# A change to a kernel

A Trainium2 kernel in Tile for eight cores. Each change is traced through the code before it is run; then its result is given, and at the end why.

## The reference

~~~python
import numpy as np
import jax
import jax.numpy as jnp
def _softmax(x, axis=-1):
    return jax.nn.softmax(x, axis=axis)
def _gelu(x):
    return jax.nn.gelu(x, approximate=True)
def _silu(x):
    return jax.nn.silu(x)
def _sigmoid(x):
    return jax.nn.sigmoid(x)
def _layernorm(x, axis=-1, eps=1e-05):
    m = jnp.mean(x, axis=axis, keepdims=True)
    v = jnp.var(x, axis=axis, keepdims=True)
    return (x - m) / jnp.sqrt(v + eps)
def _scatter_add(tgt, idx, src, axis=0):
    return tgt.at[idx].add(src)
def _segment_sum(src, seg, n):
    return jax.ops.segment_sum(src, seg, n)
kernel_name = 'mk_adaln_d1_jaxref_r8_9bf67d'
def setup_float32(seed: int=0):
    np.random.seed(seed)
    _w = jnp.asarray
    def _L0_attn_setup():
        import jax, jax.numpy as jnp
        import numpy as np
        DMODEL = 256
        HEADS = 16
        DHEAD = DMODEL // HEADS
        key = jax.random.key(0)
        ks = jax.random.split(key, 9)
        s = 0.02
        x = jax.random.normal(ks[0], (4, 256, DMODEL), dtype=jnp.float32)
        Wq = jax.random.normal(ks[1], (DMODEL, DMODEL), dtype=jnp.float32) * s
        bq = jax.random.normal(ks[2], (DMODEL,), dtype=jnp.float32) * s
        Wk = jax.random.normal(ks[3], (DMODEL, DMODEL), dtype=jnp.float32) * s
        bk = jax.random.normal(ks[4], (DMODEL,), dtype=jnp.float32) * s
        Wv = jax.random.normal(ks[5], (DMODEL, DMODEL), dtype=jnp.float32) * s
        bv = jax.random.normal(ks[6], (DMODEL,), dtype=jnp.float32) * s
        Wo = jax.random.normal(ks[7], (DMODEL, DMODEL), dtype=jnp.float32) * s
        bo = jax.random.normal(ks[8], (DMODEL,), dtype=jnp.float32) * s
        return {'x': x, 'Wq': Wq, 'bq': bq, 'Wk': Wk, 'bk': bk, 'Wv': Wv, 'bv': bv, 'Wo': Wo, 'bo': bo}
    _L0_attn_in = _L0_attn_setup()
    def _L0_ffn_setup():
        import jax, jax.numpy as jnp
        import numpy as np
        NUM_EXPERTS = 8
        TOP_K = 2
        EMB = 256
        MLP = 512
        B, S = (4, 128)
        key = jax.random.key(0)
        ks = jax.random.split(key, 5)
        scale_x = 1.0
        return {'x': jax.random.normal(ks[0], (B, S, EMB), dtype=jnp.float32), 'gate_kernel': jax.random.normal(ks[1], (EMB, NUM_EXPERTS), dtype=jnp.float32) / np.sqrt(EMB), 'w0_kernel': jax.random.normal(ks[2], (NUM_EXPERTS, EMB, MLP), dtype=jnp.float32) / np.sqrt(EMB), 'w1_kernel': jax.random.normal(ks[3], (NUM_EXPERTS, EMB, MLP), dtype=jnp.float32) / np.sqrt(EMB), 'wo_kernel': jax.random.normal(ks[4], (NUM_EXPERTS, MLP, EMB), dtype=jnp.float32) / np.sqrt(MLP)}
    _L0_ffn_in = _L0_ffn_setup()
    _L0_c = _w((lambda *s: np.random.randn(*s).astype(np.float32) * 0.05)(4, 256))
    _L0_wmod = _w((lambda *s: np.random.randn(*s).astype(np.float32) * 0.05)(256, 6 * 256) * 256 ** (-0.5))
    _d = {'L0_attn_x': _L0_attn_in['x'], 'L0_attn_Wq': _L0_attn_in['Wq'], 'L0_attn_bq': _L0_attn_in['bq'], 'L0_attn_Wk': _L0_attn_in['Wk'], 'L0_attn_bk': _L0_attn_in['bk'], 'L0_attn_Wv': _L0_attn_in['Wv'], 'L0_attn_bv': _L0_attn_in['bv'], 'L0_attn_Wo': _L0_attn_in['Wo'], 'L0_attn_bo': _L0_attn_in['bo'], 'L0_ffn_gate_kernel': _L0_ffn_in['gate_kernel'], 'L0_ffn_w0_kernel': _L0_ffn_in['w0_kernel'], 'L0_ffn_w1_kernel': _L0_ffn_in['w1_kernel'], 'L0_ffn_wo_kernel': _L0_ffn_in['wo_kernel'], 'L0_c': _L0_c, 'L0_wmod': _L0_wmod}
    _x0 = _d['L0_attn_x']
    _d['L0_attn_x'] = jax.random.normal(jax.random.fold_in(jax.random.key(0), 1), (4, 256, 256), dtype=_x0.dtype)
    del _x0
    return _d
def reference_float32(L0_attn_x, L0_attn_Wq, L0_attn_bq, L0_attn_Wk, L0_attn_bk, L0_attn_Wv, L0_attn_bv, L0_attn_Wo, L0_attn_bo, L0_ffn_gate_kernel, L0_ffn_w0_kernel, L0_ffn_w1_kernel, L0_ffn_wo_kernel, L0_c, L0_wmod):
    def _L0_attn_ref(x, Wq, bq, Wk, bk, Wv, bv, Wo, bo):
        import jax, jax.numpy as jnp
        import numpy as np
        DMODEL = 256
        HEADS = 16
        DHEAD = DMODEL // HEADS
        b, l, _ = x.shape
        q = (x @ Wq + bq).reshape(b, l, HEADS, DHEAD)
        k = (x @ Wk + bk).reshape(b, l, HEADS, DHEAD)
        v = (x @ Wv + bv).reshape(b, l, HEADS, DHEAD)
        a = jnp.einsum('blhd,bLhd->bhlL', q, k) * (1.0 / DHEAD)
        a = jax.nn.softmax(a, axis=-1)
        prefinal = jnp.einsum('bhlL,bLhd->blhd', a, v)
        out = prefinal.reshape(b, l, HEADS * DHEAD) @ Wo + bo
        return out
    def _L0_ffn_ref(x, gate_kernel, w0_kernel, w1_kernel, wo_kernel):
        import jax, jax.numpy as jnp
        import numpy as np
        NUM_EXPERTS = 8
        TOP_K = 2
        EMB = 256
        MLP = 512
        B, S = (4, 128)
        gate_logits = jnp.einsum('bsd,de->bse', x, gate_kernel)
        top_k_weights, top_k_indices = jax.lax.top_k(gate_logits, TOP_K)
        top_k_weights = jax.nn.softmax(top_k_weights.astype(jnp.float32), axis=-1).astype(x.dtype)
        one_hot = jax.nn.one_hot(top_k_indices, NUM_EXPERTS, dtype=x.dtype)
        combine = jnp.einsum('bsk,bske->bse', top_k_weights, one_hot)
        h0 = jnp.einsum('bsd,edm->bsem', x, w0_kernel)
        h1 = jnp.einsum('bsd,edm->bsem', x, w1_kernel)
        inter = jax.nn.silu(h0) * h1
        out = jnp.einsum('bse,bsem,emd->bsd', combine, inter, wo_kernel)
        return out
    x = L0_attn_x
    mod = (_silu(L0_c) @ L0_wmod).reshape(L0_c.shape[0], 6, 1, -1)
    sa, ca, ga, sb, cb, gb = (mod[:, 0], mod[:, 1], mod[:, 2], mod[:, 3], mod[:, 4], mod[:, 5])
    ga = (2 * (ga >= 0) - 1) * jnp.maximum(jnp.abs(ga), 0.25)
    gb = (2 * (gb >= 0) - 1) * jnp.maximum(jnp.abs(gb), 0.25)
    h = _layernorm(x, axis=-1) * (1 + ca) + sa
    x = x + ga * _L0_attn_ref(h, L0_attn_Wq, L0_attn_bq, L0_attn_Wk, L0_attn_bk, L0_attn_Wv, L0_attn_bv, L0_attn_Wo, L0_attn_bo)
    h = _layernorm(x, axis=-1) * (1 + cb) + sb
    x = x + gb * _L0_ffn_ref(h, L0_ffn_gate_kernel, L0_ffn_w0_kernel, L0_ffn_w1_kernel, L0_ffn_wo_kernel)
    return x
_drawn_inputs = setup_float32
def setup_float32(seed=0):
    import zlib
    import numpy as np
    out = dict(_drawn_inputs(seed))
    spreads = {}
    factors = {'L0_attn_Wq': 8.0,
     'L0_attn_bq': 8.0,
     'L0_attn_Wk': 8.0,
     'L0_attn_bk': 8.0,
     'L0_attn_Wv': 8.0,
     'L0_attn_bv': 8.0,
     'L0_attn_Wo': 8.0,
     'L0_attn_bo': 7.72}
    for name, (base, spread) in spreads.items():
        noise = np.random.default_rng([zlib.crc32(name.encode()), seed]).standard_normal(out[name].shape)
        drawn = base * np.exp(spread * noise) if base else spread * noise
        out[name] = jnp.asarray(drawn.astype(out[name].dtype))
    for name, factor in factors.items():
        out[name] = (out[name] * factor).astype(out[name].dtype)
    return out
def setup_inputs():
    return {k: jnp.asarray(v).astype(jnp.bfloat16) for k, v in setup_float32(0).items()}
def reference(**inputs):
    out = reference_float32(**{k: v.astype(jnp.float32) for k, v in inputs.items()})
    return jax.tree.map(lambda v: v.astype(jnp.bfloat16), out)
~~~

## The kernel

This version passes the check below.

~~~python
import concourse.bass as bass
from concourse import mybir
from concourse.libnrt import (
    PhysicalAddress,
    get_dma_mask_from_physical,
    logical_to_physical_core_id,
)
AF = mybir.ActivationFunctionType
ALU = mybir.AluOpType
AX = mybir.AxisListType
ET = mybir.EngineType
BF = mybir.dt.bfloat16
F32 = mybir.dt.float32
N_EXPERTS = 8
BANK = 2048
def input_shard_spec():
    batch = ("core_a", "core_b")
    return {"L0_attn_x": (batch, None, None), "L0_c": (batch, None)}
def kernel(tc, ins, outs):
    nc = tc.nc
    with (
        tc.sbuf_pool(name="sb", bufs=1) as sb,
        tc.psum_pool(name="ps", bufs=1) as ps,
        nc.allow_non_contiguous_dma(reason="bias and condition columns"),
        nc.allow_low_precision(reason="bf16 operands"),
    ):
        every = sb.tile([128, 8, 256], BF, name="every")
        with tc.manual_schedule(engines={ET.PE, ET.DVE, ET.Activation, ET.SP, ET.Pool}):
            mine, spid = compute(tc, nc, sb, ps, ins, outs)
        gather(tc, nc, every, mine, spid, outs[0])
def gather(tc, nc, every, mine, spid, out):
    with tc.collective(replica_groups=[list(range(8))], shared_outs=[every[:]], sems=1) as cc:
        (recv,) = cc.sems
        for arm in tc.SwitchCoreId([ET.Pool], n=256):
            rank = arm.logical % 8
            me = int(arm) % 128
            core = lambda r: logical_to_physical_core_id(arm.logical - rank + r, arm.node_id_4, trn_type="TRN2")
            if rank == 0:
                cc.wait_entry_barrier(synchronizes=[])
                total = sum(bin(get_dma_mask_from_physical(core(r), me)).count("1") for r in range(1, 8))
                cc.wait_inc(recv, total, acquire=[every[:]])
            else:
                pa = PhysicalAddress.from_phys(core(0))
                cc.remote_dma(
                    every[:, rank, :], mine[:], remote_sem=recv, pid=pa.pnc, routing_id=pa.rid,
                    dma_engine_mask=get_dma_mask_from_physical(me, core(0)),
                )
    o_view = out.rearrange("b (h p) d -> p (b h) d", p=128)
    nc.scalar.dma_start(out=o_view[:, 0, :], in_=mine[:])
    nc.sync.dma_start(out=o_view[:, 1:8, :], in_=every[:, 1:8, :], cond=spid == 0)
def rsqrt(dve, pool, out, var, tmp, mhalf):
    dve.tensor_scalar_add(tmp, var, 1e-5)
    pool.tensor_tensor(out, tmp, mhalf, op=ALU.pow)
def compute(tc, nc, sb, ps, ins, outs):
    pe, dve, act, pool = nc.tensor, nc.vector, nc.scalar, nc.gpsimd
    def bank(name, shape, b, dtype=F32):
        return ps.tile(shape, dtype, name=name, offset=b * BANK)
    def tile(name, shape, dtype=BF):
        return sb.tile(shape, dtype, name=name)
    x, c, wmod = ins["L0_attn_x"], ins["L0_c"], ins["L0_wmod"]
    x_sb = tile("x_sb", [128, 2, 256])
    nc.sync.dma_start(out=x_sb[:], in_=x[0].rearrange("(t p) d -> p t d", p=128))
    cT = tile("cT", [128, 2])
    act.dma_start(out=cT[:], in_=c[0].rearrange("(k p) -> p k", p=128))
    wm = tile("wm", [128, 2, 1536])
    wm_src = wmod.rearrange("(k p) n -> p k n", p=128)
    def load_mod(lo, hi):
        nc.sync.dma_start(out=wm[:, :, lo:hi], in_=wm_src[:, :, lo:hi])
    def load_w(name):
        t = tile("w" + name, [128, 2, 256])
        nc.sync.dma_start(out=t[:], in_=ins["L0_attn_W" + name].rearrange("(k p) n -> p k n", p=128))
        return t
    bpad = tile("bpad", [1, 2, 16, 32])
    brow = tile("brow", [1, 2, 256])
    def load_bpad(i, name):
        nc.sync.dma_start(out=bpad[:, i, :, 0:16], in_=ins["L0_attn_b" + name].rearrange("(h j) -> h j", j=16).unsqueeze(0))
    def load_b(i, name):
        nc.sync.dma_start(out=brow[:, i, :], in_=ins["L0_attn_b" + name][:].unsqueeze(0))
    warm = tile("warm", [128, 512])
    dve.memset(warm[:], 0.0)
    wq_pad = tile("wq_pad", [128, 2, 16, 32])
    wk_pad = tile("wk_pad", [128, 2, 16, 32])
    mpad = tile("mpad", [128, 4, 2, 4, 32])
    v_sb = tile("v_sb", [128, 2, 16, 17])
    one = tile("one", [1, 128])
    dve.memset(bpad[:, :, :, 16:32], 0.0)
    dve.memset(bpad[:, 1, :, 16:17], 1.0)
    dve.memset(one[:], 1.0)
    dve.memset(wk_pad[:], 0.0)
    dve.memset(wq_pad[:], 0.0)
    mhalf = tile("mhalf", [128, 2], F32)
    onef = tile("onef", [128, 1], F32)
    pool.memset(mhalf[:], -0.5)
    pool.memset(onef[:], 1.0)
    ident = tile("ident", [128, 128])
    pool.memset(ident[:], 1.0)
    pool.affine_select(
        out=ident[:], in_=ident[:], compare_op=ALU.is_equal, fill=0.0, base=0,
        pattern=[[-1, 128]], channel_multiplier=1,
    )
    pool.memset(mpad[:], 0.0)
    pool.memset(v_sb[:, :, :, 16:17], 1.0)
    ppid = pe.partition_id()
    load_mod(0, 512)
    wk = load_w("k")
    wq = load_w("q")
    load_bpad(1, "k")
    load_bpad(0, "q")
    wv = load_w("v")
    load_mod(512, 768)
    wo = load_w("o")
    load_b(0, "v")
    load_b(1, "o")
    load_mod(768, 1536)
    gate = tile("gate", [128, 2, 8])
    nc.sync.dma_start(out=gate[:], in_=ins["L0_ffn_gate_kernel"].rearrange("(k p) n -> p k n", p=128))
    w0s, w1s, wos = ([tile(f"{n}_{e}", [128, k, m]) for e in range(N_EXPERTS)] for n, k, m in (("w0", 2, 512), ("w1", 2, 512), ("wo", 4, 256)))
    def load_e(n, t, e):
        nc.sync.dma_start(out=t[e][:], in_=ins[f"L0_ffn_{n}_kernel"][e].rearrange("(k p) n -> p k n", p=128))
    for e in range(N_EXPERTS):
        load_e("w0", w0s, e)
        load_e("w1", w1s, e)
        if e < N_EXPERTS - 2:
            load_e("wo", wos, e)
        if e in (1, 2):
            load_e("wo", wos, N_EXPERTS - 3 + e)
    spid = nc.sync.partition_id()
    def warm_up(b, n, cols=512):
        w_ps = bank(f"warm_ps{b}", [128, 512], b)
        for _ in range(n):
            pe.matmul(w_ps[:, 0:cols], warm[:, 0:128], warm[:, 0:cols], start=True, stop=True)
    warm_up(7, 6)
    cth = tile("cth", [128, 2], F32)
    sc = tile("sc", [128, 2])
    act.activation(cth[:], cT[:], AF.Tanh, scale=0.5)
    st1 = tile("st1", [128, 2, 6], F32)
    mv1 = tile("mv1", [128, 2, 2], F32)
    rs1 = tile("rs1", [128, 2], F32)
    ve1 = tile("ve1", [128, 2], F32)
    for t in range(2):
        dve.bn_stats(st1[:, t, :], x_sb[:, t, :])
    for t in range(2):
        dve.bn_aggr(mv1[:, t, :], st1[:, t, :])
    rsqrt(dve, pool, rs1[:], mv1[:, :, 1], ve1[:], mhalf[:, 0:2])
    dve.scalar_tensor_tensor(sc[:], cth[:], 1.0, cT[:], op0=ALU.add, op1=ALU.mult)
    xc = tile("xc", [128, 2, 256])
    dg = tile("dg", [128, 2, 128])
    for t in range(2):
        dve.tensor_scalar(xc[:, t, :], x_sb[:, t, :], mv1[:, t, 0:1], None, op0=ALU.subtract)
    for t in range(2):
        dve.tensor_scalar(dg[:, t, :], ident[:], rs1[:, t : t + 1], None, op0=ALU.mult)
    sc_bc = tile("sc_bc", [128, 2, 128])
    pool.tensor_copy(sc_bc[:], sc[:].unsqueeze(2).broadcast_to([128, 2, 128]))
    modT_ps = bank("modT_ps", [128, 14], 0)
    def mod_cols(dst, j0, j1):
        for j in range(j0, j1):
            for k in range(2):
                pe.matmul(dst[:, j - j0 : j - j0 + 1], wm[:, k, j * 128 : j * 128 + 128], sc[:, k : k + 1], start=k == 0, stop=k == 1)
    mod_cols(modT_ps, 0, 4)
    modT = tile("modT", [128, 8], F32)
    act.mul(modT[:, 0:2], modT_ps[:, 0:2], 0.5)
    act.activation(modT[:, 2:4], modT_ps[:, 2:4], AF.Identity, scale=0.5, bias=onef[:])
    dve.tensor_copy(wk_pad[:, :, :, 0:16], wk[:].rearrange("p k (h j) -> p k h j", j=16))
    dve.tensor_copy(wq_pad[:, :, :, 0:16], wq[:].rearrange("p k (h j) -> p k h j", j=16))
    warm_up(7, 1)
    hT = tile("hT", [128, 2, 256])
    hT_ps = [bank(f"hT_ps{k}", [128, 256], 2 + k) for k in range(2)]
    for t in range(2):
        for k in (1, 0):
            pe.matmul(hT_ps[k][:, t * 128 : t * 128 + 128], xc[:, t, k * 128 : k * 128 + 128], dg[:, t, :], start=True, stop=True)
    act.activation(hT[:, 1, :], hT_ps[1][:], AF.Identity, scale=modT[:, 3:4], bias=modT[:, 1:2])
    dve.tensor_scalar(hT[:, 0, :], hT_ps[0][:], modT[:, 2:3], modT[:, 0:1], op0=ALU.mult, op1=ALU.add)
    for b in range(2):
        for ch in range(4):
            col = 4 + b * 4 + ch
            pe.matmul(modT_ps[:, col : col + 1], bpad[:, b, ch * 4 : ch * 4 + 4, :].rearrange("o h j -> o (h j)"), one[:, 0:1], start=True, stop=True)
    bcol = tile("bcol", [128, 10], F32)
    dve.tensor_copy(bcol[:, 0:8], modT_ps[:, 4:12])
    own = bass.ds((ppid % 2) * 128, 128)
    q_ps = bank("q_ps", [128, 4, 128], 1)
    k_ps = [bank(f"k_ps{ch}", [128, 256], 4 + ch) for ch in range(4)]
    q_sb = tile("q_sb", [128, 4, 128])
    k_sb = tile("k_sb", [128, 4, 256])
    def head_cols(w, k, ch):
        return w[:, k, ch * 4 : ch * 4 + 4, :].rearrange("p h j -> p (h j)")
    for u in range(2):
        chs = (2 * u, 2 * u + 1)
        for ch in chs:
            for k in range(2):
                pe.matmul(q_ps[:, ch, :], head_cols(wq_pad, k, ch), hT[:, k, own], start=k == 0, stop=k == 1)
        for ch in chs:
            for k in range(2):
                pe.matmul(k_ps[ch][:], head_cols(wk_pad, k, ch), hT[:, k, :], start=k == 0, stop=k == 1)
        for ch in chs:
            if u == 0:
                dve.tensor_scalar_add(k_sb[:, ch, :], k_ps[ch][:], bcol[:, 4 + ch : 5 + ch])
            act.activation(q_sb[:, ch, :], q_ps[:, ch, :], AF.Identity, bias=bcol[:, ch : ch + 1])
    for ch in (2, 3):
        act.activation(k_sb[:, ch, :], k_ps[ch][:], AF.Identity, bias=bcol[:, 4 + ch : 5 + ch])
    s_ps = [bank(f"s_ps{i}", [128, 2, 2, 256], 2 * i) for i in range(4)]
    def scores(u):
        for j in range(2):
            ch = 2 * u + j
            for gr in (0, 2, 3, 1):
                r = slice(32 * gr, 32 * gr + 32)
                pe.matmul(s_ps[2 * u + gr // 2][:, gr % 2, j, :], q_sb[r, ch, :], k_sb[r, ch, :], start=True, stop=True)
    scores(0)
    v_ps = bank("v_ps", [128, 2, 256], 4)
    for t in range(2):
        for k in range(2):
            pe.matmul(v_ps[:, t, :], hT[:, k, t * 128 : t * 128 + 128], wv[:, k, :], start=k == 0, stop=k == 1)
    act.copy(v_sb[:, :, :, 0:16], v_ps[:].rearrange("p t (h j) -> p t h j", j=16))
    graw = tile("graw", [128, 2, 256], F32)
    gs = tile("gs", [128, 2, 256], F32)
    gt = tile("gt", [128, 2, 256], F32)
    g = tile("g", [128, 2, 256], F32)
    wo_ga = tile("wo_ga", [128, 2, 256])
    bo_ga = tile("bo_ga", [1, 256])
    def gate_cols(g_ps, j):
        for k in range(2):
            pe.matmul(g_ps, sc_bc[:, k, :], wm[:, k, j * 256 : j * 256 + 256], start=k == 0, stop=k == 1)
    def clamp(i):
        pool.tensor_scalar(gs[:, i, :], graw[:, i, :], 0.0, 0.5, op0=ALU.is_ge, op1=ALU.subtract)
        pool.tensor_mul(gt[:, i, :], graw[:, i, :], gs[:, i, :])
        pool.tensor_scalar(gt[:, i, :], gt[:, i, :], 0.125, 4.0, op0=ALU.max, op1=ALU.mult)
        pool.tensor_mul(g[:, i, :], gt[:, i, :], gs[:, i, :])
    ga_ps = bank("ga_ps", [128, 256], 5)
    gate_cols(ga_ps[:], 2)
    act.mul(graw[:, 0, :], ga_ps[:], 0.5)
    clamp(0)
    pool.tensor_mul(wo_ga[:], wo[:], g[:, 0, :].unsqueeze(1).broadcast_to([128, 2, 256]))
    pool.tensor_mul(bo_ga[:], brow[:, 1, :], g[0:1, 0, :])
    qm = tile("qm", [128, 4, 128])
    pT = tile("pT", [128, 4, 2, 2, 2, 128])
    att = tile("att", [128, 2, 128])
    attT = tile("attT", [128, 2, 128])
    rsum = tile("rsum", [128, 4, 2, 2], F32)
    def row_max(i):
        s = i % 2
        m_out = mpad[:, i, :, 2 * s : 2 * s + 2, 16].rearrange("p j g -> p g j")
        dve.tensor_reduce(m_out, s_ps[i][:], axis=AX.X, op=ALU.max, negate=True)
    def shift(i):
        u, s = i // 2, i % 2
        m_ps = bank(f"m_ps{i}", [128, 2, 128], 2 * i)
        pe.matmul(m_ps[:], ident[:], q_sb[:, 2 * u : 2 * u + 2, :], start=True, stop=False, skip_group_check=True)
        for j in range(2):
            pe.matmul(m_ps[:, j, :], mpad[:, i, j].rearrange("p h j -> p (h j)"), ident[:], start=False, stop=True, skip_group_check=True)
        half = slice(64 * s, 64 * s + 64)
        act.copy(qm[half, 2 * u : 2 * u + 2, :], m_ps[half])
    def shifted(i):
        u, s = i // 2, i % 2
        st = bank(f"st_ps{i}", [128, 2, 2, 2, 128], 2 * i)
        for j in range(2):
            ch = 2 * u + j
            for kc in range(2):
                for gg in range(2):
                    gr = 2 * s + gg
                    r = slice(32 * gr, 32 * gr + 32)
                    pe.matmul(st[:, gg, j, kc, :], k_sb[r, ch, kc * 128 : kc * 128 + 128], qm[r, ch, :], start=True, stop=True)
        return st
    def probs(i, st):
        act.activation(pT[:, i], st[:], AF.Exp, scale=1.0 / 16.0)
    o_ps = {}
    def weighted(i):
        u, s = i // 2, i % 2
        o_ps[i] = bank(f"o_ps{i}", [128, 2, 2, 17], 2 * i)
        for j in range(2):
            for gg in range(2):
                h = (2 * u + j) * 4 + 2 * s + gg
                for kc in range(2):
                    pe.matmul(o_ps[i][:, j, gg, :], pT[:, i, gg, j, kc, :], v_sb[:, kc, h, :], start=kc == 0, stop=kc == 1)
    def normalize(i):
        u, s = i // 2, i % 2
        dve.reciprocal(rsum[:, i], o_ps[i][:, :, :, 16])
        a = att[:, u, :].rearrange("p (j s g d) -> p j s g d", j=2, s=2, g=2)[:, :, s]
        dve.tensor_mul(a, o_ps[i][:, :, :, 0:16], rsum[:, i].unsqueeze(3).broadcast_to([128, 2, 2, 16]))
    def att_transpose(u):
        t_ps = bank(f"t_ps{u}", [128, 128], 4 * u, BF)
        pe.transpose(t_ps[:], att[:, u, :], ident[:])
        dve.tensor_scalar_add(attT[:, u, :], t_ps[:], bcol[:, 8 + u : 9 + u])
    row_max(0)
    row_max(1)
    shift(0)
    scores(1)
    row_max(2)
    row_max(3)
    st0 = shifted(0)
    shift(1)
    probs(0, st0)
    st1_ = shifted(1)
    weighted(0)
    late = bank("late", [128, 262], 1)
    mod_cols(late[:, 256:260], 6, 10)
    for k in range(2):
        pe.matmul(late[:, 260 + k : 261 + k], brow[:, 0, k * 128 : k * 128 + 128], one[:, 0:1], start=True, stop=True)
    gate_cols(late[:, 0:256], 5)
    shift(2)
    probs(1, st1_)
    st2_ = shifted(2)
    x1 = bank("x1", [128, 256], 3)
    weighted(1)
    pe.matmul(x1[:], ident[:], x_sb[:, bass.ds(ppid % 2, 1), :].rearrange("p o d -> p (o d)"), start=True, stop=False)
    shift(3)
    probs(2, st2_)
    st3_ = shifted(3)
    probs(3, st3_)
    normalize(0)
    normalize(1)
    dve.tensor_copy(bcol[:, 8:10], late[:, 260:262])
    att_transpose(0)
    dve.tensor_scalar_mul(modT[:, 4:6], late[:, 256:258], 0.5)
    dve.tensor_scalar(modT[:, 6:8], late[:, 258:260], 0.5, 1.0, op0=ALU.mult, op1=ALU.add)
    dve.tensor_scalar_mul(graw[:, 1, :], late[:, 0:256], 0.5)
    weighted(2)
    normalize(2)
    pe.matmul(x1[:], one[:], bo_ga[:], start=False, stop=False)
    pe.matmul(x1[:], attT[:, 0, :], wo_ga[:, 0, :], start=False, stop=False)
    warm_up(5, 2)
    weighted(3)
    normalize(3)
    att_transpose(1)
    pe.matmul(x1[:], attT[:, 1, :], wo_ga[:, 1, :], start=False, stop=True)
    clamp(1)
    st2 = tile("st2", [128, 6], F32)
    mv2 = tile("mv2", [128, 2], F32)
    ve2 = tile("ve2", [128, 1], F32)
    rs2 = tile("rs2", [128, 1], F32)
    dve.bn_stats(st2[:], x1[:])
    dve.bn_aggr(mv2[:], st2[:])
    rsqrt(dve, pool, rs2[:], mv2[:, 1:2], ve2[:], mhalf[:, 0:1])
    junk = tile("junk", [128, 1], F32)
    act.activation(junk[:], onef[:], AF.Silu)
    xc2 = tile("xc2", [128, 256])
    dg2 = tile("dg2", [128, 128])
    h2T = tile("h2T", [128, 2, 128])
    dve.tensor_scalar(xc2[:], x1[:], mv2[:, 0:1], None, op0=ALU.subtract)
    dve.tensor_scalar(dg2[:], ident[:], rs2[:], None, op0=ALU.mult)
    warm_up(5, 5)
    h2_ps = [bank(f"h2_ps{k}", [128, 128], 2 * k) for k in range(2)]
    for k in (1, 0):
        pe.matmul(h2_ps[k][:], xc2[:, k * 128 : k * 128 + 128], dg2[:], start=True, stop=True)
    act.activation(h2T[:, 1, :], h2_ps[1][:], AF.Identity, scale=modT[:, 7:8], bias=modT[:, 5:6])
    dve.tensor_scalar(h2T[:, 0, :], h2_ps[0][:], modT[:, 6:7], modT[:, 4:5], op0=ALU.mult, op1=ALU.add)
    x1_sb = tile("x1_sb", [128, 256], F32)
    act.copy(x1_sb[:], x1[:])
    gb = g[:, 1, :]
    w2g = []
    for e in (N_EXPERTS - 2, N_EXPERTS - 1):
        w2g.append(tile(f"w2g_{e}", [128, 4, 256]))
        pool.tensor_mul(w2g[-1][:], wos[e][:], gb.unsqueeze(1).broadcast_to([128, 4, 256]))
    iota8 = tile("iota8", [128, 8], F32)
    for e in range(8):
        dve.memset(iota8[:, e : e + 1], float(e))
    h_banks = ((4, 5), (6, 7), (2, 3))
    its = {}
    hs = {}
    def hidden(e):
        b0, b1 = h_banks[e % 3]
        h0 = bank(f"h0_{e}", [128, 4, 128], b0)
        h1 = bank(f"h1_{e}", [128, 4, 128], b1)
        hs[e] = h0, h1
        for h, ws in ((h0, w0s), (h1, w1s)):
            for m in range(4):
                for k in range(2):
                    pe.matmul(h[:, m, :], ws[e][:, k, m * 128 : m * 128 + 128], h2T[:, k, :], start=k == 0, stop=k == 1)
    def gated(e):
        h0, h1 = hs[e]
        s0 = tile(f"s0_{e % 3}", [128, 4, 128])
        its[e] = tile(f"it_{e % 3}", [128, 4, 128])
        act.activation(s0[:], h0[:], AF.Silu)
        dve.tensor_mul(its[e][:], s0[:], h1[:])
    acc = tile("acc", [128, 256], F32)
    cw = tile("cw", [128, 8], F32)
    mine = tile("mine", [128, 256])
    def combine(e):
        y = bank(f"y_{e}", [128, 256], e % 2)
        w2 = w2g[e - N_EXPERTS + 2] if e >= N_EXPERTS - 2 else wos[e]
        for m in range(4):
            pe.matmul(y[:], its[e][:, m, :], w2[:, m, :], start=m == 0, stop=m == 3)
        if e == 0:
            dve.tensor_scalar_mul(acc[:], y[:], cw[:, 0:1])
        elif e < N_EXPERTS - 1:
            dve.scalar_tensor_tensor(acc[:], y[:], cw[:, e : e + 1], acc[:], op0=ALU.mult, op1=ALU.add)
        else:
            dve.scalar_tensor_tensor(mine[:], y[:], cw[:, e : e + 1], acc[:], op0=ALU.mult, op1=ALU.add)
    def routing():
        l_ps = bank("l_ps", [128, 8], 1)
        for k in range(2):
            pe.matmul(l_ps[:], h2T[:, k, :], gate[:, k, :], start=k == 0, stop=k == 1)
        lg = tile("lg", [128, 8], F32)
        top = tile("top", [128, 8], F32)
        idx = tile("idx", [128, 8], mybir.dt.uint32)
        idf = tile("idf", [128, 2], F32)
        dl = tile("dl", [128, 1], F32)
        th = tile("th", [128, 1], F32)
        w12 = tile("w12", [128, 2], F32)
        cw2 = tile("cw2", [128, 8], F32)
        dve.tensor_copy(lg[:], l_ps[:])
        dve.max(top[:], lg[:])
        dve.tensor_sub(dl[:], top[:, 0:1], top[:, 1:2])
        act.activation(th[:], dl[:], AF.Tanh, scale=0.5)
        dve.max_index(idx[:], top[:], lg[:])
        dve.tensor_copy(idf[:], idx[:, 0:2])
        dve.tensor_scalar(w12[:, 0:1], th[:], 0.5, 0.5, op0=ALU.mult, op1=ALU.add)
        dve.tensor_scalar(w12[:, 1:2], th[:], -0.5, 0.5, op0=ALU.mult, op1=ALU.add)
        dve.tensor_scalar(cw[:], iota8[:], idf[:, 0:1], w12[:, 0:1], op0=ALU.is_equal, op1=ALU.mult)
        dve.tensor_scalar(cw2[:], iota8[:], idf[:, 1:2], w12[:, 1:2], op0=ALU.is_equal, op1=ALU.mult)
        dve.tensor_add(cw[:], cw[:], cw2[:])
    hidden(0)
    routing()
    gated(0)
    hidden(1)
    gated(1)
    for e in range(2, N_EXPERTS):
        hidden(e)
        gated(e)
        combine(e - 2)
    dve.tensor_mul(acc[:], acc[:], gb)
    dve.tensor_add(acc[:], acc[:], x1_sb[:])
    combine(N_EXPERTS - 2)
    combine(N_EXPERTS - 1)
    return mine, spid
~~~

## The check

Each version is built for the chip and then run in the instruction-level simulator with its race detector on. The run must end, and the outputs must be finite and agree with the reference within bounds. A version can fail by a data race, a semaphore race, a deadlock, NaN or inf, wrong values, a read of memory that it has not written, or a refusal by the build. The simulator fills memory that was never written with NaN and refuses most reads of bytes that still belong to an earlier tile. Tile gives a tile its slot at its first write; tiles of one tag take their slots in the order in which the code first writes them, while other ready work may be reordered; a deadlock over slots is found when the kernel is built.

## Change 1, to the kernel above

~~~diff
--- before.py
+++ after.py
@@ -48,9 +48,9 @@
     o_view = out.rearrange("b (h p) d -> p (b h) d", p=128)
     nc.scalar.dma_start(out=o_view[:, 0, :], in_=mine[:])
     nc.sync.dma_start(out=o_view[:, 1:8, :], in_=every[:, 1:8, :], cond=spid == 0)
-def rsqrt(dve, pool, out, var, tmp, mhalf):
-    dve.tensor_scalar_add(tmp, var, 1e-5)
-    pool.tensor_tensor(out, tmp, mhalf, op=ALU.pow)
+def rsqrt(act, out, var, tmp, eps):
+    act.activation(tmp, var, AF.Ln, bias=eps)
+    act.activation(out, tmp, AF.Exp, scale=-0.5)
 def compute(tc, nc, sb, ps, ins, outs):
     pe, dve, act, pool = nc.tensor, nc.vector, nc.scalar, nc.gpsimd
     def bank(name, shape, b, dtype=F32):
@@ -82,16 +82,14 @@
     wk_pad = tile("wk_pad", [128, 2, 16, 32])
     mpad = tile("mpad", [128, 4, 2, 4, 32])
     v_sb = tile("v_sb", [128, 2, 16, 17])
-    one = tile("one", [1, 128])
+    one = tile("one", [1, 256])
     dve.memset(bpad[:, :, :, 16:32], 0.0)
     dve.memset(bpad[:, 1, :, 16:17], 1.0)
     dve.memset(one[:], 1.0)
     dve.memset(wk_pad[:], 0.0)
     dve.memset(wq_pad[:], 0.0)
-    mhalf = tile("mhalf", [128, 2], F32)
-    onef = tile("onef", [128, 1], F32)
-    pool.memset(mhalf[:], -0.5)
-    pool.memset(onef[:], 1.0)
+    eps = tile("eps", [128, 1], F32)
+    pool.memset(eps[:], 1e-5)
     ident = tile("ident", [128, 128])
     pool.memset(ident[:], 1.0)
     pool.affine_select(
@@ -106,8 +104,8 @@
     wq = load_w("q")
     load_bpad(1, "k")
     load_bpad(0, "q")
+    load_mod(512, 768)
     wv = load_w("v")
-    load_mod(512, 768)
     wo = load_w("o")
     load_b(0, "v")
     load_b(1, "o")
@@ -129,37 +127,40 @@
         w_ps = bank(f"warm_ps{b}", [128, 512], b)
         for _ in range(n):
             pe.matmul(w_ps[:, 0:cols], warm[:, 0:128], warm[:, 0:cols], start=True, stop=True)
-    warm_up(7, 6)
-    cth = tile("cth", [128, 2], F32)
+    warm_up(7, 4)
+    cex = tile("cex", [128, 2], F32)
+    cde = tile("cde", [128, 2], F32)
     sc = tile("sc", [128, 2])
-    act.activation(cth[:], cT[:], AF.Tanh, scale=0.5)
+    act.activation(cex[:], cT[:], AF.Exp, scale=-1.0)
     st1 = tile("st1", [128, 2, 6], F32)
     mv1 = tile("mv1", [128, 2, 2], F32)
+    ln1 = tile("ln1", [128, 2], F32)
     rs1 = tile("rs1", [128, 2], F32)
-    ve1 = tile("ve1", [128, 2], F32)
-    for t in range(2):
-        dve.bn_stats(st1[:, t, :], x_sb[:, t, :])
-    for t in range(2):
-        dve.bn_aggr(mv1[:, t, :], st1[:, t, :])
-    rsqrt(dve, pool, rs1[:], mv1[:, :, 1], ve1[:], mhalf[:, 0:2])
-    dve.scalar_tensor_tensor(sc[:], cth[:], 1.0, cT[:], op0=ALU.add, op1=ALU.mult)
+    dve.bn_stats(st1[:, 0, :], x_sb[:, 0, :])
+    dve.tensor_scalar(cde[:], cex[:], 3e38, 1.0, op0=ALU.min, op1=ALU.add)
+    dve.bn_stats(st1[:, 1, :], x_sb[:, 1, :])
+    dve.bn_aggr(mv1[:, 0, :], st1[:, 0, :])
+    dve.bn_aggr(mv1[:, 1, :], st1[:, 1, :])
+    rsqrt(act, rs1[:], mv1[:, :, 1], ln1[:], eps[:])
+    dve.reciprocal(cde[:], cde[:])
     xc = tile("xc", [128, 2, 256])
     dg = tile("dg", [128, 2, 128])
-    for t in range(2):
-        dve.tensor_scalar(xc[:, t, :], x_sb[:, t, :], mv1[:, t, 0:1], None, op0=ALU.subtract)
+    dve.tensor_scalar(xc[:, 0, :], x_sb[:, 0, :], mv1[:, 0, 0:1], None, op0=ALU.subtract)
+    dve.tensor_mul(sc[:], cde[:], cT[:])
+    dve.tensor_scalar(xc[:, 1, :], x_sb[:, 1, :], mv1[:, 1, 0:1], None, op0=ALU.subtract)
     for t in range(2):
         dve.tensor_scalar(dg[:, t, :], ident[:], rs1[:, t : t + 1], None, op0=ALU.mult)
     sc_bc = tile("sc_bc", [128, 2, 128])
     pool.tensor_copy(sc_bc[:], sc[:].unsqueeze(2).broadcast_to([128, 2, 128]))
-    modT_ps = bank("modT_ps", [128, 14], 0)
+    modT_ps = bank("modT_ps", [128, 4], 0)
     def mod_cols(dst, j0, j1):
         for j in range(j0, j1):
             for k in range(2):
                 pe.matmul(dst[:, j - j0 : j - j0 + 1], wm[:, k, j * 128 : j * 128 + 128], sc[:, k : k + 1], start=k == 0, stop=k == 1)
     mod_cols(modT_ps, 0, 4)
     modT = tile("modT", [128, 8], F32)
-    act.mul(modT[:, 0:2], modT_ps[:, 0:2], 0.5)
-    act.activation(modT[:, 2:4], modT_ps[:, 2:4], AF.Identity, scale=0.5, bias=onef[:])
+    act.copy(modT[:, 0:2], modT_ps[:, 0:2])
+    act.add(modT[:, 2:4], modT_ps[:, 2:4], 1.0)
     dve.tensor_copy(wk_pad[:, :, :, 0:16], wk[:].rearrange("p k (h j) -> p k h j", j=16))
     dve.tensor_copy(wq_pad[:, :, :, 0:16], wq[:].rearrange("p k (h j) -> p k h j", j=16))
     warm_up(7, 1)
@@ -170,12 +171,6 @@
             pe.matmul(hT_ps[k][:, t * 128 : t * 128 + 128], xc[:, t, k * 128 : k * 128 + 128], dg[:, t, :], start=True, stop=True)
     act.activation(hT[:, 1, :], hT_ps[1][:], AF.Identity, scale=modT[:, 3:4], bias=modT[:, 1:2])
     dve.tensor_scalar(hT[:, 0, :], hT_ps[0][:], modT[:, 2:3], modT[:, 0:1], op0=ALU.mult, op1=ALU.add)
-    for b in range(2):
-        for ch in range(4):
-            col = 4 + b * 4 + ch
-            pe.matmul(modT_ps[:, col : col + 1], bpad[:, b, ch * 4 : ch * 4 + 4, :].rearrange("o h j -> o (h j)"), one[:, 0:1], start=True, stop=True)
-    bcol = tile("bcol", [128, 10], F32)
-    dve.tensor_copy(bcol[:, 0:8], modT_ps[:, 4:12])
     own = bass.ds((ppid % 2) * 128, 128)
     q_ps = bank("q_ps", [128, 4, 128], 1)
     k_ps = [bank(f"k_ps{ch}", [128, 256], 4 + ch) for ch in range(4)]
@@ -183,33 +178,12 @@
     k_sb = tile("k_sb", [128, 4, 256])
     def head_cols(w, k, ch):
         return w[:, k, ch * 4 : ch * 4 + 4, :].rearrange("p h j -> p (h j)")
-    for u in range(2):
-        chs = (2 * u, 2 * u + 1)
-        for ch in chs:
-            for k in range(2):
-                pe.matmul(q_ps[:, ch, :], head_cols(wq_pad, k, ch), hT[:, k, own], start=k == 0, stop=k == 1)
-        for ch in chs:
-            for k in range(2):
-                pe.matmul(k_ps[ch][:], head_cols(wk_pad, k, ch), hT[:, k, :], start=k == 0, stop=k == 1)
-        for ch in chs:
-            if u == 0:
-                dve.tensor_scalar_add(k_sb[:, ch, :], k_ps[ch][:], bcol[:, 4 + ch : 5 + ch])
-            act.activation(q_sb[:, ch, :], q_ps[:, ch, :], AF.Identity, bias=bcol[:, ch : ch + 1])
-    for ch in (2, 3):
-        act.activation(k_sb[:, ch, :], k_ps[ch][:], AF.Identity, bias=bcol[:, 4 + ch : 5 + ch])
-    s_ps = [bank(f"s_ps{i}", [128, 2, 2, 256], 2 * i) for i in range(4)]
-    def scores(u):
-        for j in range(2):
-            ch = 2 * u + j
-            for gr in (0, 2, 3, 1):
-                r = slice(32 * gr, 32 * gr + 32)
-                pe.matmul(s_ps[2 * u + gr // 2][:, gr % 2, j, :], q_sb[r, ch, :], k_sb[r, ch, :], start=True, stop=True)
-    scores(0)
-    v_ps = bank("v_ps", [128, 2, 256], 4)
-    for t in range(2):
-        for k in range(2):
-            pe.matmul(v_ps[:, t, :], hT[:, k, t * 128 : t * 128 + 128], wv[:, k, :], start=k == 0, stop=k == 1)
-    act.copy(v_sb[:, :, :, 0:16], v_ps[:].rearrange("p t (h j) -> p t h j", j=16))
+    def bias_row(b, ch):
+        return bpad[:, b, ch * 4 : ch * 4 + 4, :].rearrange("o h j -> o (h j)")
+    for ch in range(4):
+        pe.matmul(k_ps[ch][:], bias_row(1, ch), one[:], start=True, stop=False, skip_group_check=True)
+    for ch in range(4):
+        pe.matmul(q_ps[:, ch, :], bias_row(0, ch), one[:, 0:128], start=True, stop=False, skip_group_check=True)
     graw = tile("graw", [128, 2, 256], F32)
     gs = tile("gs", [128, 2, 256], F32)
     gt = tile("gt", [128, 2, 256], F32)
@@ -224,12 +198,35 @@
         pool.tensor_mul(gt[:, i, :], graw[:, i, :], gs[:, i, :])
         pool.tensor_scalar(gt[:, i, :], gt[:, i, :], 0.125, 4.0, op0=ALU.max, op1=ALU.mult)
         pool.tensor_mul(g[:, i, :], gt[:, i, :], gs[:, i, :])
-    ga_ps = bank("ga_ps", [128, 256], 5)
+    ga_ps = bank("ga_ps", [128, 256], 0)
+    for ch in range(4):
+        for k in (1, 0):
+            pe.matmul(q_ps[:, ch, :], head_cols(wq_pad, k, ch), hT[:, k, own], start=False, stop=k == 0, skip_group_check=True)
+    for ch in range(4):
+        for k in (1, 0):
+            pe.matmul(k_ps[ch][:], head_cols(wk_pad, k, ch), hT[:, k, :], start=False, stop=k == 0, skip_group_check=True)
     gate_cols(ga_ps[:], 2)
-    act.mul(graw[:, 0, :], ga_ps[:], 0.5)
+    for u in range(2):
+        act.copy(q_sb[:, 2 * u : 2 * u + 2, :], q_ps[:, 2 * u : 2 * u + 2, :])
+        dve.tensor_copy(k_sb[:, 2 * u, :], k_ps[2 * u][:])
+        act.copy(k_sb[:, 2 * u + 1, :], k_ps[2 * u + 1][:])
+    act.copy(graw[:, 0, :], ga_ps[:])
     clamp(0)
     pool.tensor_mul(wo_ga[:], wo[:], g[:, 0, :].unsqueeze(1).broadcast_to([128, 2, 256]))
     pool.tensor_mul(bo_ga[:], brow[:, 1, :], g[0:1, 0, :])
+    s_ps = [bank(f"s_ps{i}", [128, 2, 2, 256], 2 * i) for i in range(4)]
+    def scores(u):
+        for j in range(2):
+            ch = 2 * u + j
+            for gr in (2, 3, 1, 0):
+                r = slice(32 * gr, 32 * gr + 32)
+                pe.matmul(s_ps[2 * u + gr // 2][:, gr % 2, j, :], q_sb[r, ch, :], k_sb[r, ch, :], start=True, stop=True)
+    scores(0)
+    v_ps = bank("v_ps", [128, 2, 256], 4)
+    for t in range(2):
+        for k in range(2):
+            pe.matmul(v_ps[:, t, :], hT[:, k, t * 128 : t * 128 + 128], wv[:, k, :], start=k == 0, stop=k == 1)
+    act.copy(v_sb[:, :, :, 0:16], v_ps[:].rearrange("p t (h j) -> p t h j", j=16))
     qm = tile("qm", [128, 4, 128])
     pT = tile("pT", [128, 4, 2, 2, 2, 128])
     att = tile("att", [128, 2, 128])
@@ -246,7 +243,10 @@
         for j in range(2):
             pe.matmul(m_ps[:, j, :], mpad[:, i, j].rearrange("p h j -> p (h j)"), ident[:], start=False, stop=True, skip_group_check=True)
         half = slice(64 * s, 64 * s + 64)
-        act.copy(qm[half, 2 * u : 2 * u + 2, :], m_ps[half])
+        if i == 3:
+            dve.tensor_copy(qm[half, 2 * u : 2 * u + 2, :], m_ps[half])
+        else:
+            act.copy(qm[half, 2 * u : 2 * u + 2, :], m_ps[half])
     def shifted(i):
         u, s = i // 2, i % 2
         st = bank(f"st_ps{i}", [128, 2, 2, 2, 128], 2 * i)
@@ -277,45 +277,45 @@
     def att_transpose(u):
         t_ps = bank(f"t_ps{u}", [128, 128], 4 * u, BF)
         pe.transpose(t_ps[:], att[:, u, :], ident[:])
-        dve.tensor_scalar_add(attT[:, u, :], t_ps[:], bcol[:, 8 + u : 9 + u])
+        dve.tensor_scalar_add(attT[:, u, :], t_ps[:], bvc[:, u : u + 1])
     row_max(0)
     row_max(1)
     shift(0)
     scores(1)
     row_max(2)
     row_max(3)
-    st0 = shifted(0)
+    probs(0, shifted(0))
     shift(1)
-    probs(0, st0)
-    st1_ = shifted(1)
+    s1 = shifted(1)
+    shift(2)
     weighted(0)
+    probs(1, s1)
+    s2 = shifted(2)
     late = bank("late", [128, 262], 1)
     mod_cols(late[:, 256:260], 6, 10)
     for k in range(2):
         pe.matmul(late[:, 260 + k : 261 + k], brow[:, 0, k * 128 : k * 128 + 128], one[:, 0:1], start=True, stop=True)
+    shift(3)
     gate_cols(late[:, 0:256], 5)
-    shift(2)
-    probs(1, st1_)
-    st2_ = shifted(2)
+    normalize(0)
+    probs(2, s2)
+    s3 = shifted(3)
     x1 = bank("x1", [128, 256], 3)
     weighted(1)
     pe.matmul(x1[:], ident[:], x_sb[:, bass.ds(ppid % 2, 1), :].rearrange("p o d -> p (o d)"), start=True, stop=False)
-    shift(3)
-    probs(2, st2_)
-    st3_ = shifted(3)
-    probs(3, st3_)
-    normalize(0)
+    pe.matmul(x1[:], one[:, 0:128], bo_ga[:], start=False, stop=False)
+    probs(3, s3)
+    bvc = tile("bvc", [128, 2], F32)
+    dve.tensor_copy(bvc[:], late[:, 260:262])
     normalize(1)
-    dve.tensor_copy(bcol[:, 8:10], late[:, 260:262])
     att_transpose(0)
-    dve.tensor_scalar_mul(modT[:, 4:6], late[:, 256:258], 0.5)
-    dve.tensor_scalar(modT[:, 6:8], late[:, 258:260], 0.5, 1.0, op0=ALU.mult, op1=ALU.add)
-    dve.tensor_scalar_mul(graw[:, 1, :], late[:, 0:256], 0.5)
+    dve.tensor_copy(modT[:, 4:6], late[:, 256:258])
+    dve.tensor_scalar_add(modT[:, 6:8], late[:, 258:260], 1.0)
+    dve.tensor_copy(graw[:, 1, :], late[:, 0:256])
+    pe.matmul(x1[:], attT[:, 0, :], wo_ga[:, 0, :], start=False, stop=False)
     weighted(2)
     normalize(2)
-    pe.matmul(x1[:], one[:], bo_ga[:], start=False, stop=False)
-    pe.matmul(x1[:], attT[:, 0, :], wo_ga[:, 0, :], start=False, stop=False)
-    warm_up(5, 2)
+    warm_up(5, 1)
     weighted(3)
     normalize(3)
     att_transpose(1)
@@ -323,31 +323,30 @@
     clamp(1)
     st2 = tile("st2", [128, 6], F32)
     mv2 = tile("mv2", [128, 2], F32)
-    ve2 = tile("ve2", [128, 1], F32)
+    ln2 = tile("ln2", [128, 1], F32)
     rs2 = tile("rs2", [128, 1], F32)
     dve.bn_stats(st2[:], x1[:])
     dve.bn_aggr(mv2[:], st2[:])
-    rsqrt(dve, pool, rs2[:], mv2[:, 1:2], ve2[:], mhalf[:, 0:1])
+    rsqrt(act, rs2[:], mv2[:, 1:2], ln2[:], eps[:])
     junk = tile("junk", [128, 1], F32)
-    act.activation(junk[:], onef[:], AF.Silu)
+    act.activation(junk[:], eps[:], AF.Silu)
     xc2 = tile("xc2", [128, 256])
     dg2 = tile("dg2", [128, 128])
     h2T = tile("h2T", [128, 2, 128])
     dve.tensor_scalar(xc2[:], x1[:], mv2[:, 0:1], None, op0=ALU.subtract)
     dve.tensor_scalar(dg2[:], ident[:], rs2[:], None, op0=ALU.mult)
-    warm_up(5, 5)
-    h2_ps = [bank(f"h2_ps{k}", [128, 128], 2 * k) for k in range(2)]
-    for k in (1, 0):
-        pe.matmul(h2_ps[k][:], xc2[:, k * 128 : k * 128 + 128], dg2[:], start=True, stop=True)
-    act.activation(h2T[:, 1, :], h2_ps[1][:], AF.Identity, scale=modT[:, 7:8], bias=modT[:, 5:6])
-    dve.tensor_scalar(h2T[:, 0, :], h2_ps[0][:], modT[:, 6:7], modT[:, 4:5], op0=ALU.mult, op1=ALU.add)
+    warm_up(5, 3)
+    for k in range(2):
+        h2_ps = bank(f"h2_ps{k}", [128, 128], 2 * k)
+        pe.matmul(h2_ps[:], xc2[:, k * 128 : k * 128 + 128], dg2[:], start=True, stop=True)
+        dve.tensor_scalar(h2T[:, k, :], h2_ps[:], modT[:, 6 + k : 7 + k], modT[:, 4 + k : 5 + k], op0=ALU.mult, op1=ALU.add)
     x1_sb = tile("x1_sb", [128, 256], F32)
     act.copy(x1_sb[:], x1[:])
     gb = g[:, 1, :]
-    w2g = []
-    for e in (N_EXPERTS - 2, N_EXPERTS - 1):
-        w2g.append(tile(f"w2g_{e}", [128, 4, 256]))
-        pool.tensor_mul(w2g[-1][:], wos[e][:], gb.unsqueeze(1).broadcast_to([128, 4, 256]))
+    w2g = {}
+    for e in (N_EXPERTS - 2, N_EXPERTS - 1, N_EXPERTS - 4, N_EXPERTS - 3):
+        w2g[e] = tile(f"w2g_{e}", [128, 4, 256])
+        pool.tensor_mul(w2g[e][:], wos[e][:], gb.unsqueeze(1).broadcast_to([128, 4, 256]))
     iota8 = tile("iota8", [128, 8], F32)
     for e in range(8):
         dve.memset(iota8[:, e : e + 1], float(e))
@@ -360,9 +359,8 @@
         h1 = bank(f"h1_{e}", [128, 4, 128], b1)
         hs[e] = h0, h1
         for h, ws in ((h0, w0s), (h1, w1s)):
-            for m in range(4):
-                for k in range(2):
-                    pe.matmul(h[:, m, :], ws[e][:, k, m * 128 : m * 128 + 128], h2T[:, k, :], start=k == 0, stop=k == 1)
+            for m, k in [(m, k) for k in range(2) for m in range(4)] if e == 0 and h is h0 else [(m, k) for m in range(4) for k in range(2)]:
+                pe.matmul(h[:, m, :], ws[e][:, k, m * 128 : m * 128 + 128], h2T[:, k, :], start=k == 0, stop=k == 1, skip_group_check=e == 0)
     def gated(e):
         h0, h1 = hs[e]
         s0 = tile(f"s0_{e % 3}", [128, 4, 128])
@@ -373,8 +371,8 @@
     cw = tile("cw", [128, 8], F32)
     mine = tile("mine", [128, 256])
     def combine(e):
-        y = bank(f"y_{e}", [128, 256], e % 2)
-        w2 = w2g[e - N_EXPERTS + 2] if e >= N_EXPERTS - 2 else wos[e]
+        y = bank(f"y_{e}", [128, 256], 2 if e == N_EXPERTS - 1 else e % 2)
+        w2 = w2g.get(e, wos[e])
         for m in range(4):
             pe.matmul(y[:], its[e][:, m, :], w2[:, m, :], start=m == 0, stop=m == 3)
         if e == 0:
@@ -383,40 +381,39 @@
             dve.scalar_tensor_tensor(acc[:], y[:], cw[:, e : e + 1], acc[:], op0=ALU.mult, op1=ALU.add)
         else:
             dve.scalar_tensor_tensor(mine[:], y[:], cw[:, e : e + 1], acc[:], op0=ALU.mult, op1=ALU.add)
-    def routing():
-        l_ps = bank("l_ps", [128, 8], 1)
-        for k in range(2):
-            pe.matmul(l_ps[:], h2T[:, k, :], gate[:, k, :], start=k == 0, stop=k == 1)
-        lg = tile("lg", [128, 8], F32)
-        top = tile("top", [128, 8], F32)
-        idx = tile("idx", [128, 8], mybir.dt.uint32)
-        idf = tile("idf", [128, 2], F32)
-        dl = tile("dl", [128, 1], F32)
-        th = tile("th", [128, 1], F32)
-        w12 = tile("w12", [128, 2], F32)
-        cw2 = tile("cw2", [128, 8], F32)
-        dve.tensor_copy(lg[:], l_ps[:])
-        dve.max(top[:], lg[:])
-        dve.tensor_sub(dl[:], top[:, 0:1], top[:, 1:2])
-        act.activation(th[:], dl[:], AF.Tanh, scale=0.5)
-        dve.max_index(idx[:], top[:], lg[:])
-        dve.tensor_copy(idf[:], idx[:, 0:2])
-        dve.tensor_scalar(w12[:, 0:1], th[:], 0.5, 0.5, op0=ALU.mult, op1=ALU.add)
-        dve.tensor_scalar(w12[:, 1:2], th[:], -0.5, 0.5, op0=ALU.mult, op1=ALU.add)
-        dve.tensor_scalar(cw[:], iota8[:], idf[:, 0:1], w12[:, 0:1], op0=ALU.is_equal, op1=ALU.mult)
-        dve.tensor_scalar(cw2[:], iota8[:], idf[:, 1:2], w12[:, 1:2], op0=ALU.is_equal, op1=ALU.mult)
-        dve.tensor_add(cw[:], cw[:], cw2[:])
+    l_ps = bank("l_ps", [128, 8], 1)
+    lg = tile("lg", [128, 8], F32)
+    top = tile("top", [128, 8], F32)
+    idx = tile("idx", [128, 8], mybir.dt.uint32)
+    idf = tile("idf", [128, 2], F32)
+    dl = tile("dl", [128, 1], F32)
+    th = tile("th", [128, 1], F32)
+    w12 = tile("w12", [128, 2], F32)
+    cw2 = tile("cw2", [128, 8], F32)
     hidden(0)
-    routing()
+    for k in range(2):
+        pe.matmul(l_ps[:], h2T[:, k, :], gate[:, k, :], start=k == 0, stop=k == 1)
+    dve.tensor_copy(lg[:], l_ps[:])
+    dve.max(top[:], lg[:])
     gated(0)
     hidden(1)
+    dve.tensor_sub(dl[:], top[:, 0:1], top[:, 1:2])
+    dve.max_index(idx[:], top[:], lg[:])
+    dve.tensor_copy(idf[:], idx[:, 0:2])
+    act.activation(th[:], dl[:], AF.Tanh, scale=0.5)
     gated(1)
+    dve.tensor_scalar(w12[:, 0:1], th[:], 0.5, 0.5, op0=ALU.mult, op1=ALU.add)
+    dve.tensor_scalar(w12[:, 1:2], th[:], -0.5, 0.5, op0=ALU.mult, op1=ALU.add)
+    dve.tensor_scalar(cw[:], iota8[:], idf[:, 0:1], w12[:, 0:1], op0=ALU.is_equal, op1=ALU.mult)
+    dve.tensor_scalar(cw2[:], iota8[:], idf[:, 1:2], w12[:, 1:2], op0=ALU.is_equal, op1=ALU.mult)
+    dve.tensor_add(cw[:], cw[:], cw2[:])
     for e in range(2, N_EXPERTS):
         hidden(e)
         gated(e)
         combine(e - 2)
-    dve.tensor_mul(acc[:], acc[:], gb)
-    dve.tensor_add(acc[:], acc[:], x1_sb[:])
+        if e == N_EXPERTS - 3:
+            dve.tensor_mul(acc[:], acc[:], gb)
+            dve.tensor_add(acc[:], acc[:], x1_sb[:])
     combine(N_EXPERTS - 2)
     combine(N_EXPERTS - 1)
     return mine, spid
~~~

### Trace

1. The hunks, in order:
- `rsqrt` becomes two ScalarE activations, `Ln` with bias `eps`, then `Exp` with scale -0.5.
- `one` grows to [1, 256]; `mhalf` and `onef` go; `eps` [128, 1] arrives.
- `load_mod(512, 768)` moves ahead of `load_w("v")`.
- SiLU of the condition becomes exp, min, add, reciprocal and multiply (`cex`, `cde`). The 0.5 factors on `modT` and `graw` go.
- `modT_ps` shrinks to 4 columns and `bcol` goes. The q and k biases enter PSUM as K=1 matmuls, into `q_ps` (bank 1) and `k_ps` (banks 4 to 7).
- `ga_ps` moves from bank 5 to bank 0; `scores(0)` and the V block move later.
- `shift(3)` evacuates on VectorE; the attention pipeline is reordered; `bvc` replaces `bcol[:, 8:10]`.
- `h2_ps` goes to a loop and `w2g` to a dict of four experts.
- `hidden(0)` gets a new order for h0; `y_7` goes to bank 2; routing is inlined; the `gb` multiply moves into the loop at e=5.

2. `rsqrt`: `tmp = Ln(var + eps)`, then `Exp(-0.5*tmp)` gives (var+eps)^-0.5. Variance is nonnegative and eps is 1e-5, so the Ln argument is positive. `pool.memset(eps[:], 1e-5)` writes the bias before any use. `junk` now reads `eps`, also written. Closed.

3. SiLU: `cex = Exp(-c)`, `cde = min(cex, 3e38) + 1`, the reciprocal is sigmoid(c), and `sc = cde * cT`. This is full SiLU, where the old `sc` was twice that. Does every consumer lose its 0.5? `modT[:, 0:2]` is a plain copy, `modT[:, 2:4]` adds 1.0, `graw[:, 0]` is a copy, and the late `modT` and `graw` are copies or add 1.0. All of them agree. Closed.

4. k biases. `pe.matmul(k_ps[ch][:], bias_row(1, ch), one[:], start=True, ...)`: lhsT is [1,128], rhs [1,256], output [128,256] fp32, 1 KiB in bank 4+ch. Each ch has its own bank. The projection then adds k=1 and k=0 with `start=False`. Nothing else starts in that bank meanwhile. Row 16 of each padded head gets the 1.0 from `bpad[:, 1, :, 16:17]`, so the max-shift row survives. Closed.

5. q biases. `q_ps` is [128, 4, 128] fp32, 4*128*4 = 2048 bytes: all four ch share bank 1. The code is `for ch in range(4): pe.matmul(q_ps[:, ch, :], bias_row(0, ch), one[:, 0:128], start=True, stop=False, skip_group_check=True)`. What does each start clear? The Trainium skill's PSUM page states that a first matmul clears the written-bits, though not the data, of the whole 2 KiB bank on each quadrant written, whichever columns it writes. All outputs cover 128 partitions, hence all four quadrants. By hand:
- ch=0 start: columns 0-127 written, bits set.
- ch=1 start: whole bank cleared, bits set only on 128-255.
- ch=2: bits only on 256-383.
- ch=3: bits only on 384-511.

Then `for ch ... for k in (1, 0): pe.matmul(q_ps[:, ch, :], ..., start=False, ...)`. ch=0, k=1 finds clear bits, so it overwrites the bias and sets them; k=0 adds. ch=1 and ch=2 do likewise. ch=3 adds onto its bias. Heads 0 to 11 therefore lose `bq`, and only heads 12 to 15 keep it. `bq` is random at 0.02 times 8, i.e. 0.16, so the values are not zero. `skip_group_check=True` does not alter the bits. This is a finding: finite but wrong q.

6. Reuse of bank 0: `modT_ps` is read by the two ScalarE writes of `modT`, which feed `hT`, before `gate_cols(ga_ps[:], 2)`. `s_ps[0]` covers banks 0 and 1, and `scores(0)` comes after the copies of `ga_ps` and `q_ps` in the code. The four gr land in banks 0, 1, 2 and 3, one row tile per bank. `v_ps` in bank 4 follows the `k_ps[0]` copy. Tile tracks these overlaps. Closed.

7. Attention order. ScalarE runs shift0 copy, probs 0, shift1 copy, shift2 copy, probs 1, probs 2, probs 3. TensorE runs shift 0, scores 1, shifted 0, shift 1, shifted 1, shift 2, weighted 0, shifted 2, late, shift 3. Is there a cycle? `weighted(0)` needs probs 0, which needs only shifted 0. `shift(2)` writes bank 4 after `row_max(2)`, which precedes it. `shift(3)`'s VectorE copy follows `row_max(3)` and precedes `normalize(0)`, which waits on weighted 0, already issued earlier on TensorE. No cycle.

8. `late` in bank 1 follows probs 0, the reader of `st_ps0`. `x1` in bank 3 follows probs 1. Its one start comes from the identity matmul; the bias, `attT` 0 and `attT` 1 add to it, with no other start in bank 3 until `hidden(2)`, after `x1_sb` in program order. `bvc` is bound and written before `att_transpose(0)` reads it through the closure. Closed.

9. `hidden(0)` for h0: the list is `[(m, k) for k in range(2) for m in range(4)]`, so the order is (0,0),(1,0),(2,0),(3,0),(0,1),(1,1),(2,1),(3,1). `h0` is [128,4,128] fp32, the whole of bank 4. Starts at k=0 for m=0..3 clear the bank each time, as in step 5. After them only m=3 has its bits set. At k=1, m=0, 1 and 2 overwrite and drop the first 128 rows of the contraction; m=3 adds. Three quarters of expert 0's h0 carries only half its sum. A second finding. h1 and other experts keep k innermost, so each group ends before the next start.

10. Does the loss reach the output? Expert 0's `Silu(h0)*h1` enters `acc` for each token routed to it, through `wo` and a gate with magnitude at least 0.25. Two of eight experts are picked per token, so a good share of tokens is hit, with error comparable to that expert's whole contribution. Nothing cancels it. The q bias loss also perturbs the softmax and, through attention, the routing logits.

11. Remaining places. `w2g` holds 6, 7, 4, 5; at e=5 `combine(3)` has just run, so `acc` holds experts 0-3, is multiplied by `gb` and gains x1; experts 4-7 carry `gb` in their weights. Correct. `y_7` in bank 2 follows `h0_5`, read by `gated(5)`. `l_ps` in bank 1 is copied to `lg` before `y_1`. The routing sequence writes `cw` before `combine(0)`. The two added `w2g` tiles cost 4 KiB per partition. Closed.

12. Weighing: two faults, both certain on every schedule since TensorE completes matmuls in program order. The q bias loss is met first, the expert 0 truncation is numerically the larger. Neither gives NaN, since overwriting puts finite products in place; no race or refusal emerged. The forecast is that the run ends with finite outputs that differ from the reference.

Verdict before the run: it gives wrong values (chance of passing: 5 in 100).

### Result

The version gave wrong values.

~~~text
AssertionError: relative error 3.585781e-02 > 2e-2
assert 0.03585781338906369 < 0.02
~~~

## Trying a fix

Steps 5 and 9 found it: repeated starts in bank 1 (`q_ps`) and bank 4 (`h0_0`) make later matmuls overwrite `bq` and half of expert 0's sums. Either can feed the 0.03585781338906369 above 0.02. Each interleaved bank needs one clearing start.

~~~diff
--- before.py
+++ after.py
@@ -184,5 +184,5 @@
         pe.matmul(k_ps[ch][:], bias_row(1, ch), one[:], start=True, stop=False, skip_group_check=True)
     for ch in range(4):
-        pe.matmul(q_ps[:, ch, :], bias_row(0, ch), one[:, 0:128], start=True, stop=False, skip_group_check=True)
+        pe.matmul(q_ps[:, ch, :], bias_row(0, ch), one[:, 0:128], start=ch == 0, stop=False, skip_group_check=True)
     graw = tile("graw", [128, 2, 256], F32)
     gs = tile("gs", [128, 2, 256], F32)
@@ -361,5 +361,5 @@
         for h, ws in ((h0, w0s), (h1, w1s)):
             for m, k in [(m, k) for k in range(2) for m in range(4)] if e == 0 and h is h0 else [(m, k) for m in range(4) for k in range(2)]:
-                pe.matmul(h[:, m, :], ws[e][:, k, m * 128 : m * 128 + 128], h2T[:, k, :], start=k == 0, stop=k == 1, skip_group_check=e == 0)
+                pe.matmul(h[:, m, :], ws[e][:, k, m * 128 : m * 128 + 128], h2T[:, k, :], start=k == 0 and (m == 0 or e > 0), stop=k == 1, skip_group_check=e == 0)
     def gated(e):
         h0, h1 = hs[e]
~~~

The first start clears the whole bank on all four quadrants. Each other column range then finds clear bits, overwrites once and adds afterwards, in TensorE order. Expert 0's h1 also works with one start. No tile, bank or instruction count changes. The remaining risk is a numerical difference hidden by the two losses; the other shared banks finish each group before the next start, so a pass is likely. Chance of passing: 91 in 100.

The patched version passed the check.

The pass confirms that the patched starts in banks 1 and 4 clear the failure together; neither hunk was run alone, and the patched version was not run on a chip. The patch cures the fault, adds no order, and keeps the early biases and the new order in `hidden(0)`. The h1 groups of expert 0, which were right already, now share one start too. Keeping k innermost for h0 would also mend bank 4.

## Why change 1 failed

The rule that decides is the one in the PSUM page of the Trainium skill: a start clears bits beyond its own columns, and a later matmul without start overwrites where a bit is clear. The earlier kernel used the same banks, but each group ran k=0 then k=1 back to back. The page measured this rule on trn2, with no error raised, so a chip would give wrong values too.

The trace in hindsight. The forecast was right. Step 5 found the first fault and step 9 the second; both recounts hold (heads 0 to 11; m=0, 1 and 2).

Step 12's "the expert 0 truncation is numerically the larger" and step 10's "comparable to that expert's whole contribution" are guesses that no run separates. The patched version keeps the rewritten `rsqrt`, the new SiLU, the reordered attention and the `w2g` split, which settles for this check the doubts closed in steps 2, 3, 6, 7, 8 and 11.

To carry over. When a change lets a `start=True` matmul fall between the first and the last matmul of another accumulation group in the same PSUM bank and quadrants, replay the written-bits for the whole bank and quadrants after each start, most of all where `skip_group_check=True` appears.
